# A change to a kernel

A Trainium2 kernel in raw Bass for eight cores. Each change is traced through the code before it is run; then its result is given, and at the end why.

## The inputs

From the reference program:

~~~python
kernel_name = 'mk_prb_d1_jaxref_1024_f42a8c'
def setup_inputs(seed: int = 0):
    np.random.seed(seed)
    _w = jnp.asarray
    def _L0_attn_setup():
        import jax, jax.numpy as jnp
        import numpy as np
        B, T = (4, 2048)
        D_MODEL = 1024
        N_HEADS = 8
        HEAD_DIM = 256
        KV_LRANK = 64
        def _orthogonalize_per_head(w):
            chunks = w.reshape(N_HEADS, HEAD_DIM, D_MODEL)
            def ns(m):
                A = m @ m.T
                Bm = 1.5 * jnp.eye(HEAD_DIM, dtype=m.dtype) - 0.5 * A
                return Bm @ m
            return jax.vmap(ns)(chunks).reshape(w.shape)
        key = jax.random.key(seed)
        ks = jax.random.split(key, 6)
        def lin(k, out_dim, in_dim):
            bound = 1.0 / np.sqrt(in_dim)
            return jax.random.uniform(k, (out_dim, in_dim), jnp.float32, -bound, bound)
        Wq = _orthogonalize_per_head(lin(ks[0], N_HEADS * HEAD_DIM, D_MODEL))
        return {'x': jax.random.normal(ks[1], (B, T, D_MODEL), jnp.float32), 'Wq': Wq, 'Wkv_down': lin(ks[2], KV_LRANK, D_MODEL), 'Wk_up': lin(ks[3], N_HEADS * HEAD_DIM, KV_LRANK), 'Wv_up': lin(ks[4], N_HEADS * HEAD_DIM, KV_LRANK), 'Wo': lin(ks[5], D_MODEL, N_HEADS * HEAD_DIM)}
    _L0_attn_in = _L0_attn_setup()
    def _L0_ffn_setup():
        import jax, jax.numpy as jnp
        import numpy as np
        HIDDEN = 1024
        INNER = 4096
        def _weight_quant(w):
            scale = 1.0 / jnp.clip(jnp.mean(jnp.abs(w)), 1e-05)
            wq = jnp.clip(jnp.round(w * scale), -1.0, 1.0) / scale
            return w + jax.lax.stop_gradient(wq - w)
        def _act_quant(x):
            scale = 127.0 / jnp.clip(jnp.max(jnp.abs(x), axis=-1, keepdims=True), 1e-05)
            xq = jnp.clip(jnp.round(x * scale), -128.0, 127.0) / scale
            return x + jax.lax.stop_gradient(xq - x)
        def _bitlinear(x, w):
            return jnp.einsum('bsi,oi->bso', _act_quant(x), _weight_quant(w))
        key = jax.random.key(seed)
        k0, k1, k2, k3 = jax.random.split(key, 4)
        x = jax.random.normal(k0, (4, 2048, HIDDEN), dtype=jnp.float32)
        w_gate = jax.random.normal(k1, (INNER, HIDDEN), dtype=jnp.float32) / np.sqrt(HIDDEN)
        w_up = jax.random.normal(k2, (INNER, HIDDEN), dtype=jnp.float32) / np.sqrt(HIDDEN)
        w_down = jax.random.normal(k3, (HIDDEN, INNER), dtype=jnp.float32) / np.sqrt(INNER)
        return {'x': x, 'w_gate': w_gate, 'w_up': w_up, 'w_down': w_down}
    _L0_ffn_in = _L0_ffn_setup()
    _d = {
        "L0_attn_x": _L0_attn_in["x"],
        "L0_attn_Wq": _L0_attn_in["Wq"],
        "L0_attn_Wkv_down": _L0_attn_in["Wkv_down"],
        "L0_attn_Wk_up": _L0_attn_in["Wk_up"],
        "L0_attn_Wv_up": _L0_attn_in["Wv_up"],
        "L0_attn_Wo": _L0_attn_in["Wo"],
        "L0_ffn_w_gate": _L0_ffn_in["w_gate"],
        "L0_ffn_w_up": _L0_ffn_in["w_up"],
        "L0_ffn_w_down": _L0_ffn_in["w_down"],
    }
    _x0 = _d["L0_attn_x"]
    _d["L0_attn_x"] = jax.random.normal(jax.random.fold_in(jax.random.key(seed), 1), (8, 4096, 1024), dtype=_x0.dtype)
    del _x0
    return _d
~~~

## The kernel

This version passes the check below. Parts that the changes do not touch are left out, as marked.

~~~python
import numpy as np
import ml_dtypes
import contextlib
import concourse.bass as bass
import concourse.mybir as mybir
from concourse.bass_utils import run_bass_kernel_spmd
F32 = mybir.dt.float32
BF16 = mybir.dt.bfloat16
AF = mybir.ActivationFunctionType
ALU = mybir.AluOpType
AX = mybir.AxisListType
T = 4096
D = 1024
# ... lines 14 to 17 left out
NTC = T // 128
NDC = D // 128
NW = 96
CM = 12582912.0
ISCL = 0.0625
class Tally:
# ... lines 24 to 28 left out
    def up(self, name, by=1):
        self.n += by
        self.seen[name] = self.n
# ... lines 32 to 43 stand in the diff
    plan += [(14 + 2 * r + g, 5, ("wo", r, g)) for r in range(8) for g in range(2)]
    plan += [(17 + 2 * r, 6, ("m", r)) for r in range(8)]
    by_iter = [[e for ti, _, e in sorted(plan) if ti == it] for it in range(PRO)]
    return by_iter
P2_LAG = 64 + 12
POS = 64 * 32 + P2_LAG + 40
def w_at(j):
    return 64 * (j // 3) + (10, 34, 50)[j % 3]
W_AT = {w_at(j): j for j in range(NW)}
def mean_at(s):
    return (666, 1359)[s - 1]
def abs_at(j):
# ... lines 56 to 61 stand in the diff
    for hu in (g // 32 - 1, g // 32):
        if 0 <= hu < 64:
            found += [(hu, kt) for kt in range(32) if 32 * hu + 5 + (kt * 29) // 32 == g]
    return found
def build(known):
# ... lines 67 to 69 left out
    x_d = dram_in("x", [T, D])
# ... lines 71 to 74 left out
    wo_d = dram_in("Wo", [D, DO])
    wg_d = dram_in("Wg", [NI, D])
    wu_d = dram_in("Wu", [NI, D])
    wd_d = dram_in("Wd", [D, NI])
    id_d = dram_in("ident", [128, 128], BF16)
# ... lines 80 to 86 stand in the diff
    wgT_d = dram("wgT_d", [D, NI])
    wuT_d = dram("wuT_d", [D, NI])
    wdT_d = dram("wdT_d", [NI, D])
    tallies = {}
    with contextlib.ExitStack() as ctx:
        def sbuf(n, s, dt):
            return ctx.enter_context(nc.sbuf_tensor(n, s, dt))
        def sig(name):
            t = Tally(ctx.enter_context(nc.semaphore("s_" + name)),
                      None if known is None else known[name])
            tallies[name] = t
            return t
        def sigs(name, n):
            return [sig(f"{name}{i}") for i in range(n)]
        arA = sbuf("arA", [128, 32768], BF16)
        arB = sbuf("arB", [128, 38912], BF16)
        arC = sbuf("arC", [128, 10240], F32)
# ... lines 104 to 110 stand in the diff
        psF = ctx.enter_context(nc.psum_tensor("psF", [128, 4096], F32))
        def bank(i, n=1):
            return psF[:, i * 512:(i + n) * 512]
        def tbank(i):
            return bank(i).bitcast(BF16)
        rsx = smf[:, 0:32]
        rsh = smf[:, 32:64]
        sgall = smf[:, 64:96]
        suall = smf[:, 96:128]
        sdall = smf[:, 128:160]
        abs_acc = smf[:, 160:256]
        bvec = smf[:, 256:260]
        scw = smf[:, 260:263]
        epsv = smf[:, 264:265]
        mu11 = smf[:, 265:266]
        wsum = smf[:, 266:267]
        sdw = smf[:, 270:271]
# ... lines 128 to 137 stand in the diff
        hqt = [arA[:, b * 4096:(b + 1) * 4096] for b in (0, 1)]
        uto = [arA[:, 8192 + b * 512: 8192 + (b + 1) * 512] for b in (0, 1)]
        def qe(qb, p, half):
# ... lines 141 to 146 left out
        pT = [arB[:, 28672 + b * 512: 29184 + b * 512] for b in range(8)]
        wqs = [arB[:, 28672 + b * 2048: 30720 + b * 2048] for b in (0, 1)]
        wot = [arB[:, 32768 + b * 2048: 34816 + b * 2048] for b in (0, 1)]
# ... lines 150 to 165 stand in the diff
        wvu = sw[:, 1024:2048]
        wkv2T = sw[:, 2048:3072]
        wkvn = sw[0:LR, 3072:4096]
# ... lines 169 to 184 stand in the diff
        p_gate, p_up, p_down, p_wo = sig("p_gate"), sig("p_up"), sig("p_down"), sig("p_wo")
# ... lines 186 to 192 stand in the diff
        by_iter = pro_plan()
        uses = [(v_tr, ("wkv",))]
        for it in range(PRO):
# ... lines 196 to 202 stand in the diff
            return 4 + use_of[e] % 4
        pass_w = []
        for slot, (src, cols, dst) in enumerate(((wg_d, D, wgT_d), (wu_d, D, wuT_d), (wd_d, NI, wdT_d))):
            for i in range(32):
                r, cb = divmod(i, cols // 1024)
                pass_w.append((src[r * 128:(r + 1) * 128, cb * 1024:(cb + 1) * 1024],
# ... lines 209 to 219 left out
        misc = [e for g in sorted(misc_at) for e in misc_at[g]]
        misc_before = {e: misc[i - 1] if i else None for i, e in enumerate(misc)}
        def misc_free(e):
# ... lines 223 to 262 stand in the diff
                sp.dma_start(out=rsm[hu % 4], in_=us[hu % 4][d:d + 1, :].rearrange("o (p c) -> o p c", c=4)).then_inc(
                    *d_r1.up(hu, 16))
                sp.wait_ge(*v_rec.at(hu))
                sp.dma_start(out=rec_d[hu, :].rearrange("(p c) -> p c", c=4), in_=rsr[hu % 4]).then_inc(*d_r2.up(hu, 16))
                sp.wait_ge(*d_r2.at(hu))
                if hu >= 4:
                    sp.wait_ge(*g_u.at(hu - 4))
                elif hu == 0:
                    sp.wait_ge(*a_abs.at(31))
                sp.dma_start(out=rbc[hu % 4][u:u + LR, :], in_=rec_d[hu:hu + 1, :].broadcast_to([LR, 512])).then_inc(
# ... lines 273 to 278 stand in the diff
            for i in range(0, 8, 2):
                sp.dma_start(out=arB[:, 0:32768].rearrange("pp (c i) -> pp c i", i=NI)[:, :, i * 512:(i + 1) * 512],
                             in_=wuT_d.rearrange("(c pp) i -> pp c i", pp=128)[:, :, i * 512:(i + 1) * 512]).then_inc(
# ... lines 282 to 289 stand in the diff
                if tc >= 2:
                    sp.wait_ge(*p_down.at(tc - 2))
                sp.dma_start(out=hqt[tc % 2].rearrange("pp (c t) -> pp c t", t=128),
                             in_=hqT_d.rearrange("(c pp) t -> pp c t", pp=128)[:, :, tc * 128:(tc + 1) * 128]).then_inc(
                    *d_hqt[tc % 2].up(tc, 16))
            sp.wait_ge(*p_up.at((NTC - 1, 7)))
            sp.wait_ge(*d_hs.at(NTC - 2))
# ... lines 297 to 305 left out
            sp.wait_ge(*d_hs.at(NTC - 1))
            for tc in range(2, NTC):
                hqt_load(tc)
            sp.wait_ge(*d_y[0].at(NTC - 2))
            sp.wait_ge(*d_y[1].at(NTC - 1))
        def tensor_program(pe):
# ... lines 312 to 318 left out
            for dc in range(NDC):
                t = pe.transpose(tbank(4)[:, dc * LR:(dc + 1) * LR], wkvn[:, dc * 128:(dc + 1) * 128], ident[0:LR, 0:LR])
            t.then_inc(*p_tr.up(("wkv",)))
            def turned(e):
                bank_wait(e)
# ... lines 324 to 332 stand in the diff
                else:
                    pe.wait_ge(*a_lat.at(e[1]))
                    for i in range(4):
                        t = pe.transpose(tbank(tb_of(e))[:, i * LR:(i + 1) * LR],
                                         latE[0][0:LR, e[1] * 512 + i * 128: e[1] * 512 + (i + 1) * 128],
                                         ident[0:LR, 0:LR])
                    t.then_inc(*p_tr.up(e))
# ... lines 340 to 342 left out
                t.then_inc(*p_tr.up(e))
# ... lines 344 to 355 left out
            def latents(ts):
                pe.wait_ge(*v_tr.at(("xn", 4 * ts + 3)))
# ... lines 358 to 369 left out
            def outs(r):
                pe.wait_ge(*a_tr.at(("wo", r, 1)))
# ... lines 372 to 382 left out
                m.then_inc(*p_m.up(r))
# ... lines 384 to 393 left out
            pe.wait_ge(*v_tr.at(("xn", 3)))
# ... lines 395 to 398 left out
            pe.wait_ge(*v_own.at(("wsum", 0)))
            pe.matmul(bank(1)[:, 0:1], ones_t[:, :], wsum, start=True, stop=True).then_inc(*p_mean.up(0))
            def shared(e):
# ... lines 402 to 415 left out
                elif e[0] == "mean":
                    pe.wait_ge(*v_own.at(("wsum", e[1])))
                    pe.matmul(bank(7)[:, 0:1], ones_t[:, :], wsum, start=True, stop=True).then_inc(*p_mean.up(e[1]))
                    return
                else:
                    j = e[1]
                    pe.wait_ge(*g_tern.at(j))
# ... lines 423 to 428 stand in the diff
            pe.wait_ge(*v_own.at(("bvec", 0)))
            pe.wait_ge(*a_q.at(1))
            pe.wait_ge(*g_own.at("zero"))
            for g in range(POS):
                g2 = g - P2_LAG
                if 0 <= g2 < 2048:
# ... lines 435 to 439 left out
                    if kt == 0 and half == 0:
                        pe.wait_ge(*a_misc.at(("bias", n)))
# ... lines 442 to 444 left out
                if g % 2 == 0 and g < 2048:
# ... lines 446 to 452 left out
                    if i == 0 and n >= 2:
                        pe.wait_ge(*a_misc.at(("q", n)))
                    for half in range(2):
                        r = half * LR
                        m = pe.matmul(bank(b + half), qe(qb, p, half)[r:r + LR, j * 128:(j + 1) * 128],
                                      latE[half][r:r + LR, c * 512:(c + 1) * 512], start=True, stop=True)
# ... lines 459 to 464 stand in the diff
                        pe.wait_ge(*a_u.at(hu - 1))
# ... lines 466 to 475 stand in the diff
                for i in range(8):
                    t = pe.transpose(tbank(6 + g % 2)[:, i * 128:(i + 1) * 128],
# ... lines 478 to 484 stand in the diff
                    if tc == 0:
                        pe.wait_ge(*d_wg[isl].at(0))
# ... lines 487 to 489 left out
                    if u >= 3:
                        pe.wait_ge(*a_sil.at(u - 3))
# ... lines 492 to 496 left out
                    if tc == 0:
                        pe.wait_ge(*d_wu[isl].at(0))
                    if u >= 3:
                        pe.wait_ge(*v_mul.at(u - 3))
                    for dc in range(NDC):
                        m = pe.matmul(bank(gu), xqt[tc % 2][:, dc * 128:(dc + 1) * 128],
# ... lines 503 to 508 stand in the diff
                inner_turned(NTC - 1, g)
            for tc in range(NTC):
                b = tc % 2
                pe.wait_ge(*d_ut[b].at(tc))
                if tc == 0:
                    pe.wait_ge(*a_sil.at(8 * NTC - 1))
                    pe.wait_ge(*v_mul.at(8 * NTC - 1))
                elif tc == 1:
                    pe.wait_ge(*a_ht.at((NTC - 1, 3)))
                else:
                    pe.wait_ge(*v_y.at(("wo", tc - 2)))
# ... lines 520 to 524 left out
                pe.wait_ge(*d_hqt[b].at(tc))
                if tc >= 2:
                    pe.wait_ge(*v_y.at(("y", tc - 2)))
                for n in range(2):
                    for ic in range(32):
                        if tc == 0 and ic % 8 == 0:
                            pe.wait_ge(*d_wd[n * 4 + ic // 8].at(0))
                        m = pe.matmul(bank(4 * b + n), hqt[b][:, ic * 128:(ic + 1) * 128],
                                      arB[:, ic * D + n * 512: ic * D + (n + 1) * 512], start=(ic == 0), stop=(ic == 31))
                m.then_inc(*p_down.up(tc))
        def vector_program(ve):
            ve.memset(epsv, 1e-5).then_inc(*v_own.up("eps"))
# ... lines 537 to 574 stand in the diff
                                   tbank(4)[:, 0:512].rearrange("pp (c r) -> pp c r", r=LR))
            i.then_inc(*v_tr.up(("wkv",)))
            for it in range(PRO + 1):
                if it < NTC:
# ... lines 579 to 586 stand in the diff
                        ve.wait_ge(*p_tr.at(e))
                        ve.tensor_copy(arA.rearrange("pp (c t) -> pp c t", t=T)[:, :, tc * 128:(tc + 1) * 128],
                                       tbank(tb_of(e)).rearrange("pp (c t) -> pp c t", t=128)).then_inc(*v_tr.up(e))
                    elif e[0] == "ln":
                        ts = e[1]
                        ve.wait_ge(*p_tr.at(e))
# ... lines 593 to 598 left out
                    elif e[0] == "m":
                        r = e[1]
                        ve.wait_ge(*p_m.at(r))
                        ve.tensor_copy(mcat.rearrange("pp (j n) -> pp j n", n=D)[:, :, r * 128:(r + 1) * 128],
                                       bank(0).rearrange("pp (j n) -> pp j n", n=128)).then_inc(*v_m.up(r))
            def mean(s, b):
                ve.wait_ge(*p_mean.at(s))
                ve.tensor_scalar(bvec[:, s:s + 1], bank(b)[:, 0:1], 1.0 / (NI * D), 1e-5, op0=ALU.mult, op1=ALU.max).then_inc(
# ... lines 607 to 616 stand in the diff
            ve.reduce_sum(wsum, abs_acc[:, 0:32], axis=AX.X).then_inc(*v_own.up(("wsum", 0)))
            mean(0, 1)
            def sums_inverse(hu):
# ... lines 620 to 622 left out
                ve.reciprocal(rsr[hu % 4], rsm[hu % 4]).then_inc(*v_rec.up(hu))
            for g in range(POS):
                for s in (1, 2):
                    if g == mean_at(s) - 20:
                        ve.wait_ge(*a_abs.at(32 * s + 31))
                        ve.reduce_sum(wsum, abs_acc[:, 32 * s: 32 * s + 32], axis=AX.X).then_inc(*v_own.up(("wsum", s)))
# ... lines 629 to 633 left out
                if g % 2 == 0 and g < 2048:
# ... lines 635 to 638 left out
                    ve.tensor_reduce(mx[n % 2].rearrange("pp (x c) -> pp c x", c=8)[:, c, j * 2: j * 2 + 2],
                                     bank((k1 % 2) * 2, 2).rearrange("pp (h k) -> pp h k", h=2), axis=AX.X,
                                     op=ALU.max).then_inc(*v_max.up(k1))
                    if i == 31:
                        ve.wait_ge(*v_max.at(k1))
                        if n >= 2:
# ... lines 645 to 650 stand in the diff
                ve.wait_ge(*v_own.at(("hmax", tc, 3)))
                ve.tensor_reduce(s[0], hacc[b], axis=AX.X, op=ALU.max).then_inc(*v_own.up(("hm", tc)))
                ve.wait_ge(*v_own.at(("hm", tc)))
                ve.tensor_scalar(s[1], s[0], suall[:, tc:tc + 1], 1e-5, op0=ALU.mult, op1=ALU.max).then_inc(
                    *v_own.up(("hclip", tc)))
                ve.wait_ge(*v_own.at(("hclip", tc)))
                ve.tensor_scalar(rsh[:, tc:tc + 1], s[1], 1.0 / 127.0, None, op0=ALU.mult)
                ve.reciprocal(s[2], s[1]).then_inc(*v_own.up(("hr", tc)))
                ve.wait_ge(*v_own.at(("hr", tc)))
                if tc >= 2:
                    ve.wait_ge(*a_th.at((tc - 2, 3)))
                ve.tensor_scalar(sxv[b], s[2], 127.0, suall[:, tc:tc + 1], op0=ALU.mult, op1=ALU.mult).then_inc(
                    *v_hs.up(tc))
            def inner_out(tc, k):
                ve.wait_ge(*a_th.at((tc, k)))
                if tc >= 1:
                    ve.wait_ge(*p_tr.at(("hq", tc - 1, k)))
                ve.tensor_scalar(hq[:, k * 1024:(k + 1) * 1024], h32[tc % 2][:, k * 1024:(k + 1) * 1024], -CM, None,
                                 op0=ALU.add).then_inc(*v_hq.up((tc, k)))
            for tc in range(NTC):
                b = tc % 2
                for isl in range(8):
# ... lines 673 to 685 stand in the diff
                if tc == 0:
                    sums_inverse(63)
# ... lines 688 to 690 left out
            ve.tensor_scalar(sdall, rsh, sdw, None, op0=ALU.mult).then_inc(*v_own.up("sd"))
            ve.wait_ge(*v_own.at("sd"))
            for tc in range(NTC):
# ... lines 694 to 698 left out
                ve.tensor_tensor(out32[b], bank(4 * b + 2, 2), x4[b], op=ALU.add).then_inc(*v_y.up(("wo", tc)))
                ve.wait_ge(*v_y.at(("wo", tc)))
                ve.wait_ge(*p_down.at(tc))
                ve.scalar_tensor_tensor(out32[b], bank(4 * b, 2), sdall[:, tc:tc + 1], out32[b],
                                        op0=ALU.mult, op1=ALU.add).then_inc(*v_y.up(("y", tc)))
        def scalar_program(ac):
            def queries_out(n, b):
                qb, p = divmod(n, 4)
                ac.activation(qe(qb, p, 0)[0:LR, :], bank(b)[0:LR, :], AF.Copy)
# ... lines 708 to 718 stand in the diff
                        ac.wait_ge(*v_own.at(("rstd", it - 2)))
                    ac.activation(st[it % 2][0], mv[it % 3][:, 1:2], AF.Sqrt, bias=epsv, scale=1.0).then_inc(
                        *a_sd.up(it))
                if 1 <= it <= NTC:
                    tc = it - 1
                    b = tc % 2
# ... lines 725 to 731 stand in the diff
                        h = e[1]
                        o = (h % 4) * 128 + (h // 4) * LR
                        ac.wait_ge(*p_w.at(h))
                        ac.activation(wpT.rearrange("pp (c r) -> pp c r", r=512)[:, :, o:o + LR],
                                      bank(0).rearrange("pp (c r) -> pp c r", r=LR), AF.Copy, scale=ISCL).then_inc(
                            *a_w.up(h))
                    elif e[0] == "lat":
                        ts = e[1]
                        ac.wait_ge(*p_lat.at(ts))
                        for half in range(2):
# ... lines 742 to 753 stand in the diff
                        if r >= 2 and g == 0:
                            ac.wait_ge(*p_m.at(r - 2))
                        ac.activation(wot[r % 2][:, g * 1024:(g + 1) * 1024], tbank(tb_of(e)), AF.Copy).then_inc(
                            *a_tr.up(e))
                for j in range(it, min(it + 1, 32)):
                    ac.wait_ge(*d_wa[j % 3].at(j))
                    ac.activation(wsa[j % 3], wsa[j % 3], AF.Abs, accum_out=abs_acc[:, j:j + 1]).then_inc(*a_abs.up(j))
# ... lines 761 to 765 left out
            def shared_out(e):
                ac.wait_ge(*p_misc.at(e))
                if e[0] == "q":
                    i = queries_out(e[1], 7)
                elif e[0] == "bias":
                    qb, p = divmod(e[1], 4)
                    for half in range(2):
                        r = LR * (1 - half)
                        i = ac.activation(qe(qb, p, half)[r:r + 1, :], bank(7)[r:r + 1, :], AF.Copy)
                else:
# ... lines 776 to 785 stand in the diff
                    ac.wait_ge(*p_s2.at(g2))
                    if g2 >= 8:
                        ac.wait_ge(*p_pv.at(divmod(g2 - 8, 32)))
                    elif g2 == 0:
                        ac.wait_ge(*p_w.at(NH - 1))
                    ac.activation(pT[g2 % 8], bank(4 + g2 % 2), AF.Exp).then_inc(*a_exp.up(g2))
                if g in ABS_AT:
                    j = ABS_AT[g]
                    ac.wait_ge(*d_we[j % 2].at(j))
                    ac.activation(wse[j % 2], wse[j % 2], AF.Abs, accum_out=abs_acc[:, j:j + 1]).then_inc(*a_abs.up(j))
# ... lines 796 to 799 left out
                if r == 0 and 0 <= hu < 64:
                    ac.wait_ge(*p_pv.at((hu, 31)))
# ... lines 802 to 810 stand in the diff
                        ac.wait_ge(*p_misc.at(("q", 31)))
                        ac.wait_ge(*d_ws[0].at(30))
# ... lines 813 to 823 left out
            def inner_round(tc, k):
# ... lines 825 to 828 left out
                ac.activation(sl, sl, AF.Copy, bias=CM, scale=sxv[b]).then_inc(*a_th.up((tc, k)))
            def inner_turned_out(tc, g):
                ac.wait_ge(*p_tr.at(("hq", tc, g)))
                if tc >= 1:
                    ac.wait_ge(*d_hs.at(tc - 1))
                elif g == 0:
                    ac.wait_ge(*d_ws[0].at(94))
                    ac.wait_ge(*d_ws[1].at(95))
                ac.activation(p1b[:, g * 1024:(g + 1) * 1024], tbank(6 + g % 2), AF.Copy).then_inc(*a_ht.up((tc, g)))
            ac.wait_ge(*g_tern.at(NW - 1))
            for tc in range(NTC):
# ... lines 840 to 848 stand in the diff
                        if isl >= 5:
                            inner_turned_out(tc - 1, isl - 5)
# ... lines 851 to 856 left out
            ac.wait_ge(*p_up.at((NTC - 1, 7)))
# ... lines 858 to 863 left out
        def gpsimd_program(gp):
# ... lines 865 to 875 left out
            def wo_load(r):
                if r >= 1:
                    gp.wait_ge(*p_tr.at(("wo", r - 1, 1)))
# ... lines 879 to 882 left out
            def wg_load(j):
                if j >= 3:
                    gp.wait_ge(*a_abs.at(j - 3))
                gp.dma_start(out=wsa[j % 3], in_=pass_w[j][0]).then_inc(*d_wa[j % 3].up(j, 16))
# ... lines 887 to 899 left out
            for it in range(NTC):
                if it + 3 < 32:
                    wg_load(it + 3)
                if 2 + it < NH:
                    wq_load(2 + it)
                r, odd = divmod(it - 14, 2)
                if not odd and 1 <= r < 8:
                    wo_load(r)
            def w_load(j):
# ... lines 909 to 915 stand in the diff
                gp.wait_ge(*a_misc.at(("w", j)))
                gp.dma_start(out=pass_w[j][1], in_=wts[j % 2].rearrange("pp (c t) -> pp c t", t=128)).then_inc(
                    *d_ws[j % 2].up(j, 16))
            def ternary(j):
# ... lines 920 to 922 left out
                if j == 0:
                    gp.wait_ge(*p_m.at(7))
                else:
                    gp.wait_ge(*g_tern.at(j - 1))
# ... lines 927 to 929 left out
                if j % 32 == 0:
                    gp.wait_ge(*v_own.at(("thr", slot)))
                gp.tensor_scalar(wlo[0], wsb[j % 3], scw[:, slot:slot + 1], -0.5, op0=ALU.mult, op1=ALU.is_lt)
                gp.tensor_scalar(wlo[1], wsb[j % 3], bvec[:, slot:slot + 1], None, op0=ALU.is_gt).then_inc(
                    *g_own.up(("sides", j)))
                gp.wait_ge(*g_own.at(("sides", j)))
                if j >= 2:
                    gp.wait_ge(*p_misc.at(("w", j - 2)))
                gp.tensor_tensor(wtr[b], wlo[1], wlo[0], op=ALU.subtract).then_inc(*g_tern.up(j))
            def a_load(j):
                if j >= 34:
                    gp.wait_ge(*a_abs.at(j - 2))
                gp.dma_start(out=wse[j % 2], in_=pass_w[j][0]).then_inc(*d_we[j % 2].up(j, 16))
            def head_end(hu):
# ... lines 944 to 948 left out
                gp.wait_ge(*g_tern.at(max(j for j in range(NW) if w_at(j) - 10 <= 32 * hu + HEAD_AT)))
                if half == 0 and n >= 2:
                    gp.wait_ge(*d_u[n % 2].at(n - 2))
                gp.tensor_tensor(ub[n % 2][u:u + LR, :], us[hu % 4][u:u + LR, :], rbc[hu % 4][u:u + LR, :],
                                 op=ALU.mult).then_inc(*g_u.up(hu))
                if half == 1:
                    u_store(n)
            def u_store(n):
                qb, p = divmod(n, 4)
                gp.wait_ge(*g_u.at(2 * n + 1))
                gp.dma_start(out=u_d[p * 128:(p + 1) * 128, qb * 512:(qb + 1) * 512], in_=ub[n % 2]).then_inc(
# ... lines 960 to 966 stand in the diff
                if g in ABS_AT and ABS_AT[g] + 1 < NW:
                    a_load(ABS_AT[g] + 1)
                if g + 10 in W_AT and 3 <= W_AT[g + 10] + 2 < NW:
# ... lines 970 to 981 left out
            for tc in range(NTC):
                b = tc % 2
                if tc == 0:
                    gp.wait_ge(*p_up.at((NTC - 1, 7)))
                    gp.wait_ge(*d_u[0].at(30))
                    gp.wait_ge(*d_u[1].at(31))
# ... lines 988 to 993 left out
                if tc >= 2:
                    gp.wait_ge(*v_y.at(("wo", tc - 2)))
                elif tc == 0:
                    gp.wait_ge(*v_hq.at((NTC - 1, 3)))
                gp.dma_start(out=x4[b], in_=x_d[tc * 128:(tc + 1) * 128, :]).then_inc(*d_x4[b].up(tc, 16))
# ... lines 999 to 1022 left out
def kernel(L0_attn_x, L0_attn_Wq, L0_attn_Wkv_down, L0_attn_Wk_up,
# ... lines 1024 to 1026 left out
    ident = np.eye(128, dtype=ml_dtypes.bfloat16)
# ... lines 1028 to 1041 left out
    return np.stack([np.asarray(r["y"], dtype=np.float32) for r in res.results],
                    axis=0)
~~~

## The check

Each version is built for the chip and then run in the instruction-level simulator with its race detector on. The run must end, and the outputs must be finite and agree with the reference within bounds. A version can fail by a data race, a semaphore race, a deadlock, NaN or inf, wrong values, a read of memory that it has not written, or a refusal by the build. The simulator fills memory that was never written with NaN and refuses most reads of bytes that still belong to an earlier tile.

## Change 1, to the kernel above

~~~diff
--- before.py
+++ after.py
@@ -32,12 +32,11 @@
         return self.sem, by
     def at(self, name):
         return self.sem, 1 if self.known is None else self.known[name]
-PRO = NTC + 10
+PRO = NTC + 6
 def lat_iter(ts):
     return max(4 * ts + 6, 10 + ts)
 def pro_plan():
-    plan = [(tc + 4, 0, ("xq", tc)) for tc in range(NTC)]
-    plan += [(tc + 1, 1, ("xn", tc)) for tc in range(NTC)]
+    plan = [(tc + 1, 1, ("xn", tc)) for tc in range(NTC)]
     plan += [(h + 1, 2, ("w", h)) for h in range(NH)]
     plan += [(lat_iter(ts), 3, ("lat", ts)) for ts in range(8)]
     plan += [(lat_iter(ts) + 2, 4, ("ln", ts)) for ts in range(8)]
@@ -56,6 +55,7 @@
     return 18 * (j - 32) + (6 if j < 64 else 24)
 ABS_AT = {abs_at(j): j for j in range(32, NW)}
 HEAD_AT = P2_LAG + 62
+XQ_AT = POS - 22
 WG_AT = {1900 + 4 * i: i for i in range(8)}
 def pv_units(g):
     found = []
@@ -80,7 +80,6 @@
     y_d = nc.dram_tensor("y", [T, D], F32, kind="ExternalOutput").ap()
     def dram(name, shape, dt=BF16):
         return nc.dram_tensor(name, shape, dt, kind="Internal").ap()
-    xqT_d = dram("xqT_d", [D, T])
     hqT_d = dram("hqT_d", [NI, T])
     u_d = dram("u_d", [512, T])
     rec_d = dram("rec_d", [64, 512], F32)
@@ -104,7 +103,7 @@
         sw = sbuf("sw", [128, 4096], BF16)
         mcat = sbuf("mcat", [128, 4096], BF16)
         p1b = sbuf("p1b", [128, 4096], BF16)
-        smf = sbuf("smf", [128, 520], F32)
+        smf = sbuf("smf", [128, 588], F32)
         ones_t = sbuf("ones_t", [128, 128], F32)
         ident = sbuf("identsb", [128, 128], BF16)
         negm = sbuf("negm", [128, 16], BF16)
@@ -128,10 +127,14 @@
         st = [[smf[:, 272 + 16 * b + i: 273 + 16 * b + i] for i in range(16)] for b in range(2)]
         bn6 = [smf[:, 304 + 16 * b: 316 + 16 * b] for b in range(2)]
         mv = [smf[:, 336 + 2 * b: 338 + 2 * b] for b in range(3)]
+        sxx = [smf[:, 586 + b: 587 + b] for b in range(2)]
         sxv = [smf[:, 344 + b: 345 + b] for b in range(2)]
         hacc = [smf[:, 348 + 4 * b: 352 + 4 * b] for b in range(2)]
         mx = [smf[:, 360 + 64 * b: 424 + 64 * b] for b in range(2)]
         rsm = [smf[:, 488 + 4 * b: 492 + 4 * b] for b in range(4)]
+        rstd = smf[:, 520:552]
+        nmean = smf[:, 552:584]
+        bfull = smf[:, 584:586]
         rsr = [smf[:, 504 + 4 * b: 508 + 4 * b] for b in range(4)]
         def xnT(dc, t0, n):
             return arA[:, dc * T + t0: dc * T + t0 + n]
@@ -150,16 +153,15 @@
         won = arB[:, 36864:38912]
         xqt = [arB[:, 32768 + b * 1024: 33792 + b * 1024] for b in (0, 1)]
         hq = arB[:, 34816:38912]
-        xst = [arC[:, b * 1024:(b + 1) * 1024] for b in range(3)]
-        xn32 = [arC[:, 3072 + b * 1024: 4096 + b * 1024] for b in range(3)]
+        xst = [arC[:, b * 1024:(b + 1) * 1024] for b in range(5)]
         wsa = [arC[:, 6144 + b * 1024: 7168 + b * 1024] for b in range(3)]
-        xqs = [arC[:, 9216 + b * 512: 9728 + b * 512].bitcast(BF16) for b in (0, 1)]
         wsb = [arC[:, b * 1024:(b + 1) * 1024] for b in range(3)]
         wse = [arC[:, 3072 + b * 5120: 4096 + b * 5120] for b in (0, 1)]
         us = [arC[:, 4096 + b * 512: 4608 + b * 512] for b in range(4)]
         rbc = [arC[:, 6144 + b * 512: 6656 + b * 512] for b in range(4)]
         h32 = [arC[:, b * 4096:(b + 1) * 4096] for b in (0, 1)]
-        sil = [arC[:, 8192 + b * 512: 8704 + b * 512] for b in range(4)]
+        sil = [arC[:, 8192 + b * 512: 8704 + b * 512] for b in range(3)]
+        xqr = arC[:, 9728:10240].bitcast(BF16)
         x4 = [arC[:, b * 1024:(b + 1) * 1024] for b in (0, 1)]
         out32 = [arC[:, 2048 + b * 1024: 3072 + b * 1024] for b in (0, 1)]
         wku = sw[:, 0:1024]
@@ -169,16 +171,17 @@
         wlo = [sw[:, b * 1024:(b + 1) * 1024] for b in (0, 1)]
         ub = [sw[:, 2048 + b * 512: 2560 + b * 512] for b in (0, 1)]
         xnb = [p1b[:, b * 1024:(b + 1) * 1024] for b in (0, 1)]
-        xq = [p1b[:, 2048 + b * 1024: 3072 + b * 1024] for b in (0, 1)]
+        def xf(tc):
+            return (p1b[:, 0:2048] if tc == 1 else sw[:, (tc % 2) * 2048:(tc % 2 + 1) * 2048]).bitcast(F32)
         wtr = [p1b[:, b * 1024:(b + 1) * 1024] for b in (0, 1)]
         wts = [p1b[:, 2048 + b * 1024: 3072 + b * 1024] for b in (0, 1)]
         d_id, d_wkv, d_up = sig("id"), sig("wkv"), sig("up")
         d_wq, d_won = sigs("wq", 2), sig("won")
-        d_x, d_xq, d_wa = sigs("x", 3), sigs("xq", 2), sigs("wa", 3)
+        d_x, d_wa = sigs("x", 5), sigs("wa", 3)
         d_we, d_r1, d_r2, d_r3 = sigs("we", 2), sig("r1"), sig("r2"), sig("r3")
         d_u, d_wb, d_ws = sigs("u", 2), sigs("wb", 3), sigs("ws", 2)
         d_wg, d_wu, d_wd = sigs("wg", 8), sigs("wu", 8), sigs("wd", 8)
-        d_xqt, d_hs, d_hqt, d_ut = sigs("xqt", 2), sig("hs"), sigs("hqt", 2), sigs("ut", 2)
+        d_xf, d_hs, d_hqt, d_ut = sigs("xf", 2), sig("hs"), sigs("hqt", 2), sigs("ut", 2)
         d_x4, d_y = sigs("x4", 2), sigs("y", 2)
         p_tr, p_w, p_lat, p_q, p_m = sig("p_tr"), sig("p_w"), sig("p_lat"), sig("p_q"), sig("p_m")
         p_mean, p_s1, p_s2, p_pv, p_misc = sig("p_mean"), sig("p_s1"), sig("p_s2"), sig("p_pv"), sig("p_misc")
@@ -186,7 +189,7 @@
         v_own, v_nrm, v_xq, v_tr, v_m = sig("v_own"), sig("v_nrm"), sig("v_xq"), sig("v_tr"), sig("v_m")
         v_max, v_negm, v_rec = sig("v_max"), sig("v_negm"), sig("v_rec")
         v_mul, v_hs, v_hq, v_y = sig("v_mul"), sig("v_hs"), sig("v_hq"), sig("v_y")
-        a_sd, a_xnb, a_tq, a_abs, a_tr = sig("a_sd"), sig("a_xnb"), sig("a_tq"), sig("a_abs"), sig("a_tr")
+        a_sd, a_xnb, a_tq, a_xt, a_abs, a_tr = sig("a_sd"), sig("a_xnb"), sig("a_tq"), sig("a_xt"), sig("a_abs"), sig("a_tr")
         a_w, a_lat, a_q, a_exp, a_misc = sig("a_w"), sig("a_lat"), sig("a_q"), sig("a_exp"), sig("a_misc")
         a_sil, a_th, a_ht, a_u = sig("a_sil"), sig("a_th"), sig("a_ht"), sig("a_u")
         g_own, g_tern, g_u = sig("g_own"), sig("g_tern"), sig("g_u")
@@ -196,7 +199,7 @@
             for e in by_iter[it]:
                 if e[0] in ("xn", "ln"):
                     uses.append((v_tr, e))
-                elif e[0] in ("xq", "wo"):
+                elif e[0] == "wo":
                     uses.append((a_tr, e))
         use_of = {e: u for u, (_, e) in enumerate(uses)}
         def tb_of(e):
@@ -223,40 +226,19 @@
             return v_own.at(("bvec", e[1])) if e[0] == "mean" else a_misc.at(e)
         def sync_program(sp):
             sp.dma_start(out=ident[:], in_=id_d).then_inc(*d_id.up(0, 16))
-            def x_load(tc):
-                if tc >= 3:
-                    sp.wait_ge(*v_nrm.at(("xn32", tc - 3)))
-                    sp.wait_ge(*a_xnb.at(tc - 3))
-                sp.dma_start(out=xst[tc % 3][:, :], in_=x_d[tc * 128:(tc + 1) * 128, :]).then_inc(
-                    *d_x[tc % 3].up(tc, 16))
-            def xq_store(tc):
-                sp.wait_ge(*a_tr.at(("xq", tc)))
-                sp.dma_start(out=xqT_d.rearrange("(c pp) t -> pp c t", pp=128)[:, :, tc * 128:(tc + 1) * 128],
-                             in_=xqs[tc % 2].rearrange("pp (c t) -> pp c t", t=128)).then_inc(*d_xq[tc % 2].up(tc, 16))
-            for tc in range(3):
-                x_load(tc)
             for tc in range(NTC):
-                if tc + 3 < NTC:
-                    x_load(tc + 3)
-                if tc >= 3:
-                    xq_store(tc - 3)
-            for tc in range(NTC - 3, NTC):
-                xq_store(tc)
-            def xqt_load(tc):
+                if tc >= 5:
+                    sp.wait_ge(*a_xnb.at(tc - 5))
+                sp.dma_start(out=xst[tc % 5][:, :], in_=x_d[tc * 128:(tc + 1) * 128, :]).then_inc(
+                    *d_x[tc % 5].up(tc, 16))
+            def xf_load(tc):
                 if tc >= 2:
-                    sp.wait_ge(*p_up.at((tc - 2, 7)))
-                sp.dma_start(out=xqt[tc % 2].rearrange("pp (c t) -> pp c t", t=128),
-                             in_=xqT_d.rearrange("(c pp) t -> pp c t", pp=128)[:, :, tc * 128:(tc + 1) * 128]).then_inc(
-                    *d_xqt[tc % 2].up(tc, 16))
+                    sp.wait_ge(*v_xq.at(tc - 2))
+                sp.dma_start(out=xf(tc), in_=x_d[tc * 128:(tc + 1) * 128, :]).then_inc(*d_xf[tc % 2].up(tc, 16))
             def hq_store(tc):
                 sp.wait_ge(*a_ht.at((tc, 3)))
                 sp.dma_start(out=hqT_d.rearrange("(c pp) t -> pp c t", pp=128)[:, :, tc * 128:(tc + 1) * 128],
                              in_=p1b.rearrange("pp (c t) -> pp c t", t=128)).then_inc(*d_hs.up(tc, 16))
-            sp.wait_ge(*d_xq[0].at(NTC - 2))
-            sp.wait_ge(*d_xq[1].at(NTC - 1))
-            sp.wait_ge(*p_m.at(7))
-            xqt_load(0)
-            xqt_load(1)
             def sums_round(hu):
                 u, d = (hu % 2) * LR, (1 - hu % 2) * LR
                 sp.wait_ge(*a_u.at(hu))
@@ -273,6 +255,10 @@
                     *d_r3.up(hu, 16))
             for hu in range(63):
                 sums_round(hu)
+            sp.wait_ge(*g_tern.at(NW - 1))
+            xf_load(0)
+            sp.wait_ge(*p_misc.at(("w", NW - 1)))
+            xf_load(1)
             sp.wait_ge(*p_pv.at((63, 31)))
             sp.wait_ge(*d_ws[0].at(62))
             sp.wait_ge(*d_ws[1].at(63))
@@ -282,8 +268,11 @@
                     *d_wu[i].up(0, 16))
             sums_round(63)
             for tc in range(NTC):
+                if tc == 1:
+                    sp.wait_ge(*d_u[0].at(30))
+                    sp.wait_ge(*d_u[1].at(31))
                 if tc + 2 < NTC:
-                    xqt_load(tc + 2)
+                    xf_load(tc + 2)
                 if tc >= 1:
                     hq_store(tc - 1)
             def hqt_load(tc):
@@ -324,9 +313,6 @@
                 if e[0] == "xn":
                     src, n = xnb[e[1] % 2], 8
                     pe.wait_ge(*a_xnb.at(e[1]))
-                elif e[0] == "xq":
-                    src, n = xq[e[1] % 2], 8
-                    pe.wait_ge(*v_xq.at(e[1]))
                 elif e[0] == "wo":
                     src, n = won[:, e[2] * 1024:(e[2] + 1) * 1024], 8
                     pe.wait_ge(*d_won.at(e[1]))
@@ -423,6 +409,19 @@
                     for i in range(8):
                         m = pe.transpose(tbank(7)[:, i * 128:(i + 1) * 128], wtr[j % 2][:, i * 128:(i + 1) * 128], ident[:])
                 m.then_inc(*p_misc.up(e))
+            def rows_turned(tc, b):
+                if tc == 0:
+                    pe.wait_ge(*a_misc.at(misc[-1]))
+                elif tc == 1:
+                    pe.wait_ge(*a_u.at(63))
+                elif tc == 2:
+                    pe.wait_ge(*a_xt.at(1))
+                else:
+                    pe.wait_ge(*a_ht.at((tc - 3, 2)))
+                pe.wait_ge(*v_xq.at(tc))
+                for i in range(8):
+                    t = pe.transpose(tbank(b)[:, i * 128:(i + 1) * 128], xqr[:, i * 128:(i + 1) * 128], ident[:])
+                t.then_inc(*p_tr.up(("xq", tc)))
             for own, name in uses[-4:]:
                 pe.wait_ge(*own.at(name))
             pe.wait_ge(*v_m.at(7))
@@ -459,6 +458,8 @@
                     m.then_inc(*p_s1.up(k1))
                 for e in misc_at.get(g, []):
                     shared(e)
+                if g == XQ_AT:
+                    rows_turned(0, 7)
                 for hu, kt in pv_units(g2):
                     pe.wait_ge(*a_exp.at(32 * hu + kt))
                     if kt == 0 and hu > 0:
@@ -466,10 +467,10 @@
                     pe.matmul(bank(6), latV[hu % 2][:, kt, :], pT[(32 * hu + kt) % 8],
                               start=(kt == 0), stop=(kt == 31)).then_inc(*p_pv.up((hu, kt)))
             def inner_turned(tc, g):
-                if tc == 0 and g == 0:
-                    pe.wait_ge(*a_u.at(63))
+                if g == 0 and tc < NTC - 1:
+                    pe.wait_ge(*a_xt.at(tc + 2 if tc + 2 < NTC else NTC - 1))
                 elif tc == 0 and g == 1:
-                    pe.wait_ge(*a_misc.at(misc[-1]))
+                    pe.wait_ge(*a_xt.at(0))
                 else:
                     pe.wait_ge(*a_ht.at((tc, g - 2) if g >= 2 else (tc - 1, g + 2)))
                 pe.wait_ge(*v_hq.at((tc, g)))
@@ -478,7 +479,7 @@
                                      hq[:, (g * 8 + i) * 128:(g * 8 + i + 1) * 128], ident[:])
                 t.then_inc(*p_tr.up(("hq", tc, g)))
             for tc in range(NTC):
-                pe.wait_ge(*d_xqt[tc % 2].at(tc))
+                pe.wait_ge(*a_xt.at(tc))
                 for isl in range(8):
                     u = 8 * tc + isl
                     gg, gu = u % 3, 3 + u % 3
@@ -503,6 +504,8 @@
                                       arB[:, dc * NI + isl * 512: dc * NI + (isl + 1) * 512],
                                       start=(dc == 0), stop=(dc == NDC - 1))
                     m.then_inc(*p_up.up((tc, isl)))
+                    if isl == 3 and tc + 1 < NTC:
+                        rows_turned(tc + 1, 6)
                     if tc >= 1 and isl >= 4:
                         inner_turned(tc - 1, isl - 4)
             for g in range(4):
@@ -537,38 +540,17 @@
             ve.memset(ones_t[:, :], 1.0).then_inc(*v_own.up("ones"))
             def stats(tc):
                 b = tc % 2
-                ve.wait_ge(*d_x[tc % 3].at(tc))
-                ve.bn_stats(bn6[b][:, 0:6], xst[tc % 3][:, 0:512])
-                ve.bn_stats(bn6[b][:, 6:12], xst[tc % 3][:, 512:1024]).then_inc(*v_own.up(("bn", tc)))
+                ve.wait_ge(*d_x[tc % 5].at(tc))
+                ve.bn_stats(bn6[b][:, 0:6], xst[tc % 5][:, 0:512])
+                ve.bn_stats(bn6[b][:, 6:12], xst[tc % 5][:, 512:1024]).then_inc(*v_own.up(("bn", tc)))
                 ve.wait_ge(*v_own.at(("bn", tc)))
                 ve.bn_aggr(mv[tc % 3], bn6[b]).then_inc(*v_nrm.up(("mv", tc)))
             def normal(tc):
-                b = tc % 2
-                s = st[b]
                 ve.wait_ge(*a_sd.at(tc))
-                ve.reciprocal(s[1], s[0]).then_inc(*v_own.up(("rstd", tc)))
+                ve.reciprocal(rstd[:, tc:tc + 1], st[tc % 2][0]).then_inc(*v_own.up(("rstd", tc)))
                 ve.wait_ge(*v_own.at(("rstd", tc)))
-                ve.tensor_scalar(s[2], mv[tc % 3][:, 0:1], s[1], -1.0, op0=ALU.mult, op1=ALU.mult).then_inc(
-                    *v_nrm.up(("nm", tc)))
-                ve.wait_ge(*v_nrm.at(("nm", tc)))
-                ve.tensor_scalar(xn32[tc % 3], xst[tc % 3], s[1], s[2], op0=ALU.mult, op1=ALU.add).then_inc(
-                    *v_nrm.up(("xn32", tc)))
-                ve.wait_ge(*v_nrm.at(("xn32", tc)))
-                ve.tensor_reduce(s[3], xn32[tc % 3], axis=AX.X, op=ALU.max, apply_absolute_value=True).then_inc(
-                    *v_own.up(("amax", tc)))
-                ve.wait_ge(*v_own.at(("amax", tc)))
-                ve.tensor_scalar(s[4], s[3], 1e-5, None, op0=ALU.max).then_inc(*v_own.up(("clip", tc)))
-                ve.wait_ge(*v_own.at(("clip", tc)))
-                ve.tensor_scalar(rsx[:, tc:tc + 1], s[4], 1.0 / 127.0, None, op0=ALU.mult)
-                ve.reciprocal(s[5], s[4]).then_inc(*v_own.up(("ra", tc)))
-                ve.wait_ge(*v_own.at(("ra", tc)))
-                ve.tensor_scalar(sxv[b], s[5], 127.0, None, op0=ALU.mult).then_inc(*v_nrm.up(("sx", tc)))
-            def rounded(tc):
-                b = tc % 2
-                ve.wait_ge(*a_tq.at(tc))
-                if tc >= 2:
-                    ve.wait_ge(*p_tr.at(("xq", tc - 2)))
-                ve.tensor_scalar(xq[b], xn32[tc % 3], -CM, None, op0=ALU.add).then_inc(*v_xq.up(tc))
+                ve.tensor_scalar(nmean[:, tc:tc + 1], mv[tc % 3][:, 0:1], rstd[:, tc:tc + 1], -1.0, op0=ALU.mult,
+                                 op1=ALU.mult).then_inc(*v_nrm.up(("nm", tc)))
             ve.wait_ge(*p_tr.at(("wkv",)))
             for o in (0, LR):
                 i = ve.tensor_copy(wkv2T.rearrange("pp (c r) -> pp c r", r=128)[:, :, o:o + LR],
@@ -579,8 +561,6 @@
                     stats(it)
                 if 1 <= it <= NTC:
                     normal(it - 1)
-                if 3 <= it <= NTC + 2:
-                    rounded(it - 3)
                 for e in by_iter[it - 1] if it else []:
                     if e[0] == "xn":
                         tc = e[1]
@@ -607,10 +587,7 @@
                     *v_own.up(("bvec", s)))
                 ve.wait_ge(*v_own.at(("bvec", s)))
                 ve.reciprocal(scw[:, s:s + 1], bvec[:, s:s + 1])
-                if s < 2:
-                    ve.tensor_scalar((sgall, suall)[s], rsx, bvec[:, s:s + 1], None, op0=ALU.mult).then_inc(*v_own.up(("sc", s)))
-                else:
-                    ve.tensor_copy(sdw, bvec[:, 2:3]).then_inc(*v_own.up(("sc", s)))
+                ve.tensor_copy(bfull[:, s:s + 1] if s < 2 else sdw, bvec[:, s:s + 1]).then_inc(*v_own.up(("sc", s)))
                 ve.wait_ge(*v_own.at(("sc", s)))
                 ve.tensor_scalar(bvec[:, s:s + 1], bvec[:, s:s + 1], 0.5, None, op0=ALU.mult).then_inc(*v_own.up(("thr", s)))
             ve.wait_ge(*a_abs.at(31))
@@ -645,6 +622,30 @@
                             ve.wait_ge(*p_misc.at(("bias", n - 2)))
                         ve.tensor_reduce(negm[:, (n % 2) * 8:(n % 2) * 8 + 8], mx[n % 2].rearrange("pp (x c) -> pp x c", c=8),
                                          axis=AX.X, op=ALU.max, negate=True).then_inc(*v_negm.up(n))
+            def rows_scaled(tc):
+                b = tc % 2
+                s = st[b]
+                ve.wait_ge(*d_xf[b].at(tc))
+                ve.tensor_scalar(xf(tc), xf(tc), rstd[:, tc:tc + 1], nmean[:, tc:tc + 1], op0=ALU.mult, op1=ALU.add).then_inc(
+                    *v_nrm.up(("xn32", tc)))
+                ve.wait_ge(*v_nrm.at(("xn32", tc)))
+                ve.tensor_reduce(s[3], xf(tc), axis=AX.X, op=ALU.max, apply_absolute_value=True).then_inc(*v_own.up(("amax", tc)))
+                ve.wait_ge(*v_own.at(("amax", tc)))
+                ve.tensor_scalar(s[4], s[3], 1e-5, None, op0=ALU.max).then_inc(*v_own.up(("clip", tc)))
+                ve.wait_ge(*v_own.at(("clip", tc)))
+                ve.tensor_scalar(rsx[:, tc:tc + 1], s[4], 1.0 / 127.0, None, op0=ALU.mult)
+                ve.reciprocal(s[5], s[4]).then_inc(*v_own.up(("ra", tc)))
+                ve.wait_ge(*v_own.at(("ra", tc)))
+                ve.tensor_scalar(sgall[:, tc:tc + 1], rsx[:, tc:tc + 1], bfull[:, 0:1], None, op0=ALU.mult)
+                ve.tensor_scalar(suall[:, tc:tc + 1], rsx[:, tc:tc + 1], bfull[:, 1:2], None, op0=ALU.mult)
+                ve.tensor_scalar(sxx[b], s[5], 127.0, None, op0=ALU.mult).then_inc(*v_nrm.up(("sx", tc)))
+            def rows_rounded(tc):
+                ve.wait_ge(*a_tq.at(tc))
+                if tc >= 1:
+                    ve.wait_ge(*p_tr.at(("xq", tc - 1)))
+                ve.tensor_scalar(xqr, xf(tc), -CM, None, op0=ALU.add).then_inc(*v_xq.up(tc))
+            rows_scaled(0)
+            rows_rounded(0)
             def scaled(tc):
                 b = tc % 2
                 s = st[b]
@@ -673,13 +674,17 @@
                     u = 8 * tc + isl
                     ve.wait_ge(*a_sil.at(u))
                     ve.wait_ge(*p_up.at((tc, isl)))
-                    ve.tensor_tensor(h32[b][:, isl * 512:(isl + 1) * 512], bank(3 + u % 3), sil[u % 4],
+                    ve.tensor_tensor(h32[b][:, isl * 512:(isl + 1) * 512], bank(3 + u % 3), sil[u % 3],
                                      op=ALU.mult).then_inc(*v_mul.up(u))
                     if isl % 2 == 1:
                         k = isl // 2
                         ve.wait_ge(*v_mul.at(u))
                         ve.tensor_reduce(hacc[b][:, k:k + 1], h32[b][:, k * 1024:(k + 1) * 1024], axis=AX.X,
                                          op=ALU.max, apply_absolute_value=True).then_inc(*v_own.up(("hmax", tc, k)))
+                    if tc + 1 < NTC and isl == 0:
+                        rows_scaled(tc + 1)
+                    if tc + 1 < NTC and isl == 2:
+                        rows_rounded(tc + 1)
                     if tc >= 1 and 3 <= isl < 7:
                         inner_out(tc - 1, isl - 3)
                 scaled(tc)
@@ -708,11 +713,6 @@
                 return ac.activation(qe(qb, p, 1)[LR:128, :], bank(b)[LR:128, :], AF.Copy)
             ac.wait_ge(*v_own.at("eps"))
             for it in range(PRO + 1):
-                if 2 <= it <= NTC + 1:
-                    tc = it - 2
-                    b = tc % 2
-                    ac.wait_ge(*v_nrm.at(("sx", tc)))
-                    ac.activation(xn32[tc % 3], xn32[tc % 3], AF.Copy, bias=CM, scale=sxv[b]).then_inc(*a_tq.up(tc))
                 if it < NTC:
                     ac.wait_ge(*v_nrm.at(("mv", it)))
                     if it >= 2:
@@ -725,7 +725,7 @@
                     ac.wait_ge(*v_nrm.at(("nm", tc)))
                     if tc >= 2:
                         ac.wait_ge(*p_tr.at(("xn", tc - 2)))
-                    ac.activation(xnb[b], xst[tc % 3], AF.Identity, bias=st[b][2], scale=st[b][1]).then_inc(
+                    ac.activation(xnb[b], xst[tc % 5], AF.Identity, bias=nmean[:, tc:tc + 1], scale=rstd[:, tc:tc + 1]).then_inc(
                         *a_xnb.up(tc))
                 for e in by_iter[it - 1] if it else []:
                     if e[0] == "w":
@@ -742,12 +742,6 @@
                             r = half * LR
                             i = ac.activation(latE[half][r:r + LR, ts * 512:(ts + 1) * 512], bank(1)[r:r + LR, :], AF.Copy)
                         i.then_inc(*a_lat.up(ts))
-                    elif e[0] == "xq":
-                        tc = e[1]
-                        ac.wait_ge(*p_tr.at(e))
-                        if tc >= 2:
-                            ac.wait_ge(*d_xq[tc % 2].at(tc - 2))
-                        ac.activation(xqs[tc % 2], tbank(tb_of(e)), AF.Copy).then_inc(*a_tr.up(e))
                     elif e[0] == "wo":
                         _, r, g = e
                         ac.wait_ge(*p_tr.at(e))
@@ -776,10 +770,19 @@
                     j = e[1]
                     if j >= 2:
                         ac.wait_ge(*d_ws[j % 2].at(j - 2))
-                    elif j == 0:
-                        ac.wait_ge(*p_tr.at(("xq", NTC - 1)))
                     i = ac.activation(wts[j % 2], tbank(7), AF.Copy)
                 i.then_inc(*a_misc.up(e))
+            def rows_round(tc):
+                b = tc % 2
+                ac.wait_ge(*v_nrm.at(("sx", tc)))
+                ac.activation(xf(tc), xf(tc), AF.Copy, bias=CM, scale=sxx[b]).then_inc(*a_tq.up(tc))
+            def rows_turned_out(tc, bk):
+                ac.wait_ge(*p_tr.at(("xq", tc)))
+                if tc == 0:
+                    ac.wait_ge(*p_m.at(7))
+                elif tc >= 2:
+                    ac.wait_ge(*p_up.at((tc - 2, 7)))
+                ac.activation(xqt[tc % 2], tbank(bk), AF.Copy).then_inc(*a_xt.up(tc))
             for g in range(POS):
                 g2 = g - P2_LAG
                 if 0 <= g2 < 2048:
@@ -802,9 +805,11 @@
                     if hu >= 4:
                         ac.wait_ge(*d_r1.at(hu - 4))
                         ac.wait_ge(*g_u.at(hu - 4))
-                    elif hu == 0:
-                        ac.wait_ge(*v_xq.at(NTC - 1))
                     ac.activation(us[hu % 4], bank(6), AF.Copy).then_inc(*a_u.up(hu))
+                if g == XQ_AT - 20:
+                    rows_round(0)
+                if g == XQ_AT + 3:
+                    rows_turned_out(0, 7)
                 if g in WG_AT:
                     i = WG_AT[g]
                     if i == 0:
@@ -840,9 +845,13 @@
                 for isl in range(8):
                     u = 8 * tc + isl
                     ac.wait_ge(*p_gate.at(u))
-                    if u >= 4:
-                        ac.wait_ge(*v_mul.at(u - 4))
-                    ac.activation(sil[u % 4], bank(u % 3), AF.Silu, scale=sgall[:, tc:tc + 1]).then_inc(*a_sil.up(u))
+                    if u >= 3:
+                        ac.wait_ge(*v_mul.at(u - 3))
+                    ac.activation(sil[u % 3], bank(u % 3), AF.Silu, scale=sgall[:, tc:tc + 1]).then_inc(*a_sil.up(u))
+                    if tc + 1 < NTC and isl == 1:
+                        rows_round(tc + 1)
+                    if tc + 1 < NTC and isl == 4:
+                        rows_turned_out(tc + 1, 6)
                     if tc >= 1:
                         if 2 <= isl < 6:
                             inner_round(tc - 1, isl - 2)
@@ -909,7 +918,6 @@
                 if j >= 3:
                     gp.wait_ge(*g_tern.at(j - 3))
                 else:
-                    gp.wait_ge(*v_nrm.at(("xn32", NTC - 1)))
                     gp.wait_ge(*a_xnb.at(NTC - 1))
                 gp.dma_start(out=wsb[j % 3], in_=pass_w[j][0]).then_inc(*d_wb[j % 3].up(j, 16))
             def w_store(j):
@@ -960,7 +968,6 @@
                     *d_u[n % 2].up(n, 16))
             for j in range(3):
                 w_load(j)
-            gp.wait_ge(*v_xq.at(NTC - 1))
             gp.wait_ge(*a_abs.at(31))
             a_load(32)
             for g in range(POS):
~~~

### Trace

1. The diff in order.
- `PRO` drops to 38 and the `xq` plan entries go. `XQ_AT = POS - 22` is new and `xqT_d` is removed.
- `smf` grows from 520 to 588 columns, with new `sxx`, `rstd`, `nmean`, `bfull`.
- `xst` goes from 3 to 5 slots, `xn32` and `xqs` go, `sil` goes to 3 slots, `xqr` is new, and `xf(tc)` lies over `sw` or `p1b`.
- Semaphores: `d_x` 5, `d_xf` 2 and `a_xt` are added; `d_xq` and `d_xqt` are removed.
- SP now reloads `x` into `xf`. PE gets `rows_turned` on bank 7 (tc 0) or bank 6, with new waits in `inner_turned`.
- DVE: `normal` is cut down, `mean` writes `bfull`, and `rows_scaled` and `rows_rounded` are added.
- ACT: `rows_round` and `rows_turned_out` are added, and several waits go. GpSimd loses two waits.

2. Layout. POS = 2048+76+40 = 2164, so XQ_AT = 2142. `smf` ends: `rsr` at 520, `rstd` 520:552, `nmean` 552:584, `bfull` 584:586, `sxx` 586:588, all disjoint. The allocations per partition in bytes are `arA` 65536, `arB` 77824, `arC` 40960, three of 8192 (24576), `smf` 2352, `ones_t` 512, `identsb` 256, `negm` 32: 212048. The Trainium skill's SBUF page gives about 208 KiB usable, so about 800 bytes remain.

3. Prologue. The last planned events are xn(31) at 32, lat(7) at 34 and ln(7) at 36; `range(38)` holds them all. `xst[tc % 5]` occupies `arC` 0:5120, and `wsa` starts at 6144. Reloading slot tc%5 waits `a_xnb.at(tc - 5)`; that activation waited `nm`, which DVE issued after its own stats, so both readers are done.

4. `normal`: is `mv[tc % 3]` overwritten while the nmean operation reads it, now that the wait on `nm` is gone? The slot returns three tiles later. Before that DVE waits `("rstd", tc+1)`, incremented by a later DVE instruction; ScalarE and VectorE queues are strict FIFO by the PSUM page. The Sqrt reading `mv` is covered by `a_sd`. Closed.

5. Removed GpSimd waits. `w_load(0..2)` writes `arC` 0:3072, that is `xst[0..2]`, and keeps `a_xnb.at(NTC - 1)`. `a_load(32)` writes 3072:4096 = `xst[3]`, after those waits on the same queue. `wtr[1]` lies over `xnb[1]`, which xn(31) reads at PE iteration 32, after `p_m(7)` at 31: does `ternary(1)` overtake it? `ternary(0)` also waits `("thr", 0)`, which comes after `p_mean(0)`, a matmul PE issues after the prologue; matmuls complete in program order. Ordered.

6. Removed ACT waits. `us[0..3]` is 4096:6144 and, of the buffers used before it, meets only `xst[4]`, whose readers are stats that ACT already waited for and ACT's own activations, which its wait on `p_pv` covers because PE had waited `a_xnb`. `wts` (`p1b` 2048:4096) no longer shares with `xq`.

7. `xf` storage. xf(0) is `sw` 0:2048 = `wlo`; its load waits `g_tern.at(95)`, whose subtract reads `wlo` last. xf(1) is `p1b` 0:2048 = `wtr`; it waits `p_misc.at(("w", 95))`. xf(2) waits `v_xq.at(0)`. xf(3) is `sw` 2048:4096 over `ub`; SP at tc = 1 first waits `d_u[0].at(30)` and `d_u[1].at(31)`. xf(31) waits `v_xq.at(29)`. `inner_turned_out(0, 0)` writes `p1b` 0:1024 over xf(1), but it waits p_tr("hq",0,0), issued after rows_turned(1), which waited `v_xq.at(1)`. Closed.

8. Start-up deadlock question: ACT stops at g = 2122 in `rows_round(0)` until DVE leaves its whole POS loop. DVE's last sums there, hu = 62, need `a_u(62)`. PV(63,0) on PE waits `a_u(62)`, and ACT's exponent 2046 at g = 2122 waits `p_pv` 2038 = (63,22). So `a_u(62)` must precede that point on ACT. SP issues xf_load(0) right after sums_round(62), before its wait on `p_pv.at((63, 31))`, which does need ACT past 2122. `g_tern(95)` is queued around 2024, before head_end(59) at 2026. No cycle.

9. First tile onward. DVE gives sx(0), ACT a_tq(0), DVE v_xq(0); PE at 2142 waits `a_misc.at(misc[-1])` for bank 7; ACT at 2145 copies to `xqt[0]` after `p_m.at(7)`, freeing `wot`. `xqr` is `arC` 9728:10240, beyond `sil[2]` (ends 9728) and `wse[1]` (ends 9216). Its rewrite waits `p_tr("xq", tc-1)`.

10. Bank 6 by trips. tc 0: rows_turned(1) waits `a_u(63)`. tc 1: rows_turned(2) waits a_xt(1), inner_turned(0,0) waits a_xt(2), (0,1) on bank 7 waits a_xt(0), (0,2) waits a_ht(0,0). tc 2: rows_turned(3) waits a_ht(0,2). In the middle, rows_turned(16) waits a_ht(13,2), the preceding bank-6 reader.

11. The end: at tc 31 there is no rows_turned, and inner_turned(30,0) waits only `a_xt.at(31)`, though bank 6 was last read for a_ht(29,2). Is it a bank conflict? It also waits v_hq(30,0), which waits a_th(30,0). ACT runs inner_round(30,0) at tc 31, isl 2, and inner_turned_out(29,2) at tc 30, isl 7, earlier on its FIFO. The read has finished. inner_turned(31,0) returns to a_ht(30,2).

12. Steady-state deadlock. In trip tc: DVE isl 0 scales tc+1, ACT isl 1 rounds, DVE isl 2 subtracts, PE after isl 3 transposes, ACT isl 4 copies, PE at isl 4 waits a_xt(tc+1). PE reaches isl 3 needing only mul isl 0 and sil isl 0, and gate isl 4 comes before the inner_turned wait, so ACT is not starved. Silu(u) waits v_mul(u-3), matching `sil[u % 3]`; of ACT's work, each such multiply needs only what ACT issues earlier. SP loads xf(tc+1) in trip tc-1, behind hq_store(tc-3). For xf(2), sums_round(63) needs DVE's sums_inverse(63) after trip 0, whereas rows_scaled(2) comes in trip 1. The later hq_store waits follow no new circle.

13. Values and scalars. `rsx` is completed before use, because `ra` comes later on DVE and is waited. `sgall` and `suall` columns precede the `sx` increment, which ACT waits before silu. `bfull` keeps the unhalved means, copied before the 0.5 multiply, with `sc` waited. `sxx` is separate from `sxv`, and st[3..5] from the st[0..2] of `scaled`. `sxx[b]` is rewritten only after a_tq(tc-2). xqt[tc%2] waits p_up(tc-2,7).

14. Forecast: every suspicion closed. The riskiest new access is the bank-6 write of inner_turned(30,0), closed by `pe.wait_ge(*v_hq.at((tc, g)))` through ACT's order. The residual doubt is the left-out lines and the margin of about 800 bytes. A pass is expected.

Verdict before the run: it passes the check (chance of passing: 83 in 100).

### Result

The version passed the check.

## Why change 1 passed

A near version deadlocked:

~~~text
DeadlockException: Deadlock detected!
simulate(): machine quiescent with 5 timeline(s) still parked — deadlock:
  Core 0: DVE waits for SP, SP waits for DVE.
  Core 0: DVE is stuck at I-26094 (EventSemaphore, just before kernel.py:626): s_xf1 (Sem151) is 0 and must be >= 16. SP I-562 (DMACopy, kernel.py:236) would add 16, but comes 7 instructions after I-555, where SP is stuck; 15 more instructions would add to it.
  Core 0: SP is stuck at I-555 (EventSemaphore, just before kernel.py:247): s_v_rec (Sem182) is 63 and must be >= 64. DVE I-26150 (Reciprocal, kernel.py:597) would add 1, but comes 56 instructions after I-26094, where DVE is stuck.
[cut]
~~~

From that version to this one (the hunks that bear on the fault; 4 others are left out):

~~~diff
--- before.py
+++ after.py
@@ -172,5 +172,6 @@
         ub = [sw[:, 2048 + b * 512: 2560 + b * 512] for b in (0, 1)]
         xnb = [p1b[:, b * 1024:(b + 1) * 1024] for b in (0, 1)]
-        xf = [sw[:, b * 2048:(b + 1) * 2048].bitcast(F32) for b in (0, 1)]
+        def xf(tc):
+            return (p1b[:, 0:2048] if tc == 1 else sw[:, (tc % 2) * 2048:(tc % 2 + 1) * 2048]).bitcast(F32)
         wtr = [p1b[:, b * 1024:(b + 1) * 1024] for b in (0, 1)]
         wts = [p1b[:, 2048 + b * 1024: 3072 + b * 1024] for b in (0, 1)]
@@ -257,4 +258,6 @@
             sp.wait_ge(*g_tern.at(NW - 1))
             xf_load(0)
+            sp.wait_ge(*p_misc.at(("w", NW - 1)))
+            xf_load(1)
             sp.wait_ge(*p_pv.at((63, 31)))
             sp.wait_ge(*d_ws[0].at(62))
@@ -265,8 +268,8 @@
                     *d_wu[i].up(0, 16))
             sums_round(63)
-            sp.wait_ge(*d_u[0].at(30))
-            sp.wait_ge(*d_u[1].at(31))
-            xf_load(1)
             for tc in range(NTC):
+                if tc == 1:
+                    sp.wait_ge(*d_u[0].at(30))
+                    sp.wait_ge(*d_u[1].at(31))
                 if tc + 2 < NTC:
                     xf_load(tc + 2)
~~~

The place most likely to break was the load of the second row tile. In trip 0 DVE runs `rows_scaled(1)` at `isl == 0`, which waits `d_xf[b].at(tc)` for tile 1, while `sums_inverse(63)` comes later in DVE's program.

In the near version SP issued `xf_load(1)` only after `sums_round(63)`, whose `sp.wait_ge(*v_rec.at(hu))` needs DVE's 64th reciprocal. The message shows exactly this circle: `s_xf1` is 0 and must reach 16, its DMA I-562 comes after SP's stuck I-555, `s_v_rec` is 63 of 64, and its reciprocal I-26150 comes 56 instructions after DVE's stuck I-26094.

In this version `xf_load(1)` stands before `sums_round(63)`. That is possible because `xf(1)` lies over `p1b[:, 0:2048]`, the `wtr` buffers, and not over `ub`, so it need not wait for the last `u` stores. Its guard `sp.wait_ge(*p_misc.at(("w", NW - 1)))` covers the last PE read of `wtr`. The waits on `d_u` move to `tc == 1`, ahead of `xf_load(3)`, the first tile that lies over `ub`.

The deciding rule comes from the code and the message: each engine passes its waits in program order, so no wait may need an increment queued behind it in a circle.

The trace in hindsight. The forecast was right. Step 12 comes nearest, but thinly: it contrasts `sums_round(63)` with `rows_scaled(2)` in trip 1. Its words "SP loads xf(tc+1) in trip tc-1" do not cover tile 1, which is loaded before the loop and needed in trip 0, before `sums_inverse(63)`. Step 7 gives the new place and guard of xf(1), and step 8 places xf_load(0) before the stuck area; neither names the circle.

Step 10's "rows_turned(16) waits a_ht(13,2), the preceding bank-6 reader" is right: inner_turned(14,0) runs only after rows_turned(16) in trip 15, so the reader before it is (13,2).

Steps 5, 8 and 12 lean partly on left-out lines for the order inside the engine programs. The pass settles the SBUF margin of about 800 bytes for the build and simulator only; the chip is not run.

To carry over. When a buffer is reloaded inside a fused loop, check for the first trips that the loading queue issues each load before any wait that needs the consuming engine to get past that load, and that the buffer chosen is free that early.
